# A change to a kernel

A Trainium2 kernel in raw Bass. Each change is traced through the code before it is run; then its result is given, and at the end why.

## The inputs

The reference program's inputs, by name, type and shape:

~~~text
x: float32 [8, 256, 256]
cond_64: float32 [8, 64]
fside_16xSxS_0: float32 [16, 256, 256]
mask_BxS_bk0: bool [8, 256]
L0_cond_wt: float32 [8, 256]
L0_cond_wg: float32 [8, 64]
L0_cond_w_gate: float32 [8, 256, 128]
L0_cond_w_up: float32 [8, 256, 128]
L0_cond_w_down: float32 [8, 128, 256]
L0_cond_sw_gate: float32 [256, 256]
L0_cond_sw_up: float32 [256, 256]
L0_cond_sw_down: float32 [256, 256]
L0_ffn_Wg: float32 [256, 8]
L0_ffn_bg: float32 [8]
L0_ffn_W1: float32 [8, 256, 512]
L0_ffn_b1: float32 [8, 512]
L0_ffn_W2: float32 [8, 512, 256]
L0_ffn_b2: float32 [8, 256]
L1_cond_g_in: float32 [256]
L1_cond_null_attn_bias: float32 [16]
L1_cond_Wq: float32 [256, 1024]
L1_cond_Wkv: float32 [256, 128]
L1_cond_Wo: float32 [1024, 256]
L1_cond_g_out: float32 [256]
L1_ffn_gate_w: float32 [16, 256]
L1_ffn_expert_bias: float32 [16]
L1_ffn_w1: float32 [16, 128, 256]
L1_ffn_b1: float32 [16, 128]
L1_ffn_w2: float32 [16, 256, 128]
L1_ffn_b2: float32 [16, 256]
L1_ffn_w3: float32 [16, 128, 256]
L1_ffn_b3: float32 [16, 128]
L1_ffn_sw1: float32 [256, 256]
L1_ffn_sb1: float32 [256]
L1_ffn_sw2: float32 [256, 256]
L1_ffn_sb2: float32 [256]
L1_ffn_sw3: float32 [256, 256]
L1_ffn_sb3: float32 [256]
~~~

## The kernel

This version passes the check below. Parts that the changes do not touch are left out, as marked.

~~~python
from contextlib import ExitStack
import concourse.bass as bass
from concourse import mybir
F32 = mybir.dt.float32
F16 = mybir.dt.float16
I32 = mybir.dt.int32
U32 = mybir.dt.uint32
U8 = mybir.dt.uint8
ALU = mybir.AluOpType
ACT = mybir.ActivationFunctionType
AX_X = mybir.AxisListType.X
P = 128
BATCH, SEQ, DIM = 8, 256, 256
TOKENS = BATCH * SEQ
TT = TOKENS // P
KD = DIM // P
PAIRS = 2 * TOKENS
RING = 4
ROWS = 8
PAIR = 2
DEEP = 3
ROWS_DEEP = 2 * PAIR * DEEP
HEADS, DH = 16, 64
# ... lines 24 to 30 left out
QUAD = 4
CHUNKS = 2
UNITS = CHUNKS * TT // QUAD
KEPT = 4
# ... lines 35 to 40 stand in the diff
    return not isinstance(s0, int) or 0 <= s0 + off < n
def wait(eng, sem, value):
    if not isinstance(value, int) or value > 0:
        eng.wait_ge(sem, value)
def steps(eng, n, body, lead, lag, first=RING, by=RING):
# ... lines 46 to 57 left out
    def __init__(self, sem, name, depth=RING, part_of=None):
# ... lines 59 to 67 left out
        self.before = list(ring.count)
# ... lines 69 to 71 left out
        self.after = list(ring.count)
class Stage:
    def __init__(self, sem, name, experts, src, loads, eps):
        self.name, self.E, self.NT, self.src, self.loads, self.eps = name, experts, slot_tiles(experts), src, loads, eps
        self.weights_loaded = sem(f"{name}_weights_loaded")
        self.tok_turned = sem(f"{name}_tok_turned")
        self.tokT_ready = sem(f"{name}_tokT_ready")
        self.logits_done = sem(f"{name}_logits_done")
        self.route_step = sem(f"{name}_route_step")
        self.exp_wanted = sem(f"{name}_exp_wanted")
        self.exp_done = sem(f"{name}_exp_done")
# ... lines 83 to 88 stand in the diff
        self.homed = sem(f"{name}_homed") if name == "d" else None
        self.routed = sem(f"{name}_routed")
        self.combined = sem(f"{name}_combined")
# ... lines 92 to 94 left out
        self.name, self.n, self.hw, self.hk, self.kind, self.st = name, n, hw, hk, kind, st
# ... lines 96 to 106 left out
class Shared:
    def __init__(self, sem, name, kept, per_quad, x_of, hT, parts, w_in, w_out, b_in):
# ... lines 109 to 111 left out
        self.part_ready = sem(f"{name}_part_ready")
        self.h_leaky = sem(f"{name}_h_leaky") if b_in is None else None
# ... lines 114 to 116 left out
    def parts_after(self, i):
        return 2 * min(i + 1, KEPT) + max(0, i + 1 - KEPT)
# ... lines 119 to 158 left out
def build(nc, io):
    ctx = ExitStack()
    with ctx:
        def sb(name, shape, dt=F32):
            return ctx.enter_context(nc.sbuf_tensor(name, shape, dt))
        def sem(name):
            return ctx.enter_context(nc.semaphore(name))
        def carve(region, sizes):
            at, parts = 0, []
# ... lines 168 to 181 left out
        a_xT = x2[:, :, :].rearrange("p t n -> p (t n)")
# ... lines 183 to 191 left out
        b_w1, b_w2, b_b1, b_b2 = carve(region_bd, [RING * 1024, 8192, 32, 2048])
        b_w1 = b_w1.rearrange("p (r n) -> p r n", r=RING)
        b_w2 = b_w2.rearrange("p (e k n) -> p e k n", e=8, k=4)
        b_b1 = b_b1.rearrange("p (e n) -> p e n", e=8)
        b_b2 = b_b2.rearrange("p (e n) -> p e n", e=8)
# ... lines 197 to 221 left out
        xT, hT = carve(inner, [DEEP * PAIR * DIM, RING * PAIR * P])
        logitsT = hT.rearrange("p (r n) -> p r n", r=2)
        xT = xT.rearrange("p (r i k n) -> p r i k n", r=DEEP, i=PAIR, k=KD)
        hT = hT.rearrange("p (r i n) -> p r i n", r=RING, i=PAIR)
        b_xT = b_xT.rearrange("p (r k n) -> p r k n", r=2, k=KD)
        b_hT = b_hT.rearrange("p (r n) -> p r n", r=RING)
# ... lines 228 to 233 stand in the diff
        ys = ys.rearrange("p (r n) -> p r n", r=RING)
        d_ys = gat.rearrange("p (r n) -> p r n", r=ROWS)
        gat = gat.rearrange("p (r c n) -> p r c n", r=RING, c=2)
# ... lines 237 to 267 left out
        ident = sb("ident", [P, P])
        before16 = sb("before16", [P, P], F16)
        ones16 = sb("ones16", [P, P], F16)
        iota_p16 = sb("iota_p16", [P, P], F16)
        iota_t = sb("iota_t", [P, 48])
        iota_128 = sb("iota_128", [P, 48])
        token_id1 = sb("token_id1", [P, 2, TT])
# ... lines 275 to 277 left out
        ones_f = sb("ones_f", [P, P])
        a_wt = sb("a_wt", [P, KD, 8])
        b_wg = sb("b_wg", [P, KD, 8])
        b_bg = sb("b_bg", [P, 8])
        d_gw = sb("d_gw", [P, KD, 16])
        d_eb = sb("d_eb", [P, 16])
        condT = sb("condT", [64, BATCH])
        a_wgT = sb("a_wgT", [64, 8])
        cg = sb("cg", [64, BATCH, 8])
        lg_g = sb("lg_g", [P, BATCH, 8])
        g_in = sb("g_in", [P, KD])
        d_sb2 = sb("d_sb2", [P, DIM])
        g_out = sb("g_out", [P, DIM])
        nvb = sb("nvb", [P, DH])
        nv2 = sb("nv2", [P, 1])
        nk2 = sb("nk2", [P, 1])
        nullb = sb("nullb", [P, HEADS])
        mask8 = sb("mask8", [P, BATCH, SEQ], U8)
# ... lines 296 to 305 left out
        psY = ctx.enter_context(nc.psum_tensor("psY", [P, 512], F32))
        psL = ctx.enter_context(nc.psum_tensor("psL", [P, 512], F32))
        psM = ctx.enter_context(nc.psum_tensor("psM", [P, 512], F32))
# ... lines 309 to 327 left out
        consts_made = sem("consts_made")
        first_loaded = sem("first_loaded")
        consts_loaded = sem("consts_loaded")
# ... lines 331 to 368 left out
        A = stage("a", 8, io["x"], 4, 1e-20)
        B = stage("b", 8, y0_dram, 3, 1e-9)
# ... lines 371 to 381 left out
        def shared(name, kept, per_quad, x_of, hT, parts, w_in, w_out, b_in):
# ... lines 383 to 385 left out
        a_xT = a_xT.rearrange("p (k t) -> p k t", k=KD)
# ... lines 387 to 391 left out
        A.shared = shared("as", A.tokT_ready, QUAD, a_x_of, a_hT, a_parts, a_sgu, a_sdown, None)
        B.shared = None
        D.shared = shared("ds", D.tokT_ready, QUAD // QT, d_x_of, d_hT, d_parts, d_s13, d_s2, d_sb13)
        B.token_ready, D.token_ready = A.combined, sem("d_token_ready")
        D.dispatched = Use(RingOf((rows_gathered_deep, ROWS, ROWS_DEEP)), 4 * BATCH)
        A.ffn, B.ffn, D.ffn = fA, fB, fD
# ... lines 398 to 405 left out
        class Experts:
# ... lines 407 to 409 left out
            def fetch(self, s0, o):
                if live(s0, o, self.f.n):
                    self.eng.reg_load(self.registers[o % self.depth], tile_expert[0:1, bass.ds(s0 + o, 1)])
            def of(self, o):
                return self.eng.snap(self.registers[o % self.depth], min_val=0, max_val=self.f.st.E - 1)
        def pe_turn_tokens(pe, st, rows, t, banks, u):
            wait(pe, st.tokT_ready, t - len(banks) + 1)
# ... lines 417 to 422 stand in the diff
                for t in range(QUAD * q, QUAD * q + QUAD):
# ... lines 424 to 441 stand in the diff
            pe.wait_ge(st.token_ready, t + 1)
            pe_turn_tokens(pe, st, xr[:, t % RING, :], t, router_x, t)
        def pe_router_logits(pe, st, w, t):
            pe.wait_ge(st.tokT_ready, t + 1)
            for k in range(KD):
# ... lines 447 to 455 stand in the diff
            oh_et = oh16[:, 0:n].rearrange("p (t e) -> p e t", e=st.E)
            pe.matmul(psM[:, 0:n], before16[:, :], oh_et, start=True, stop=True)
# ... lines 458 to 471 stand in the diff
            if 2 <= i < KEPT + 2:
                pe.wait_ge(sh.part_ready, sh.parts_after(i - 2))
            elif i >= KEPT + 2:
                pe.wait_ge(sh.h_ready, i - 1)
            for n, bank in enumerate((psH, psHT)):
                at = (n * CHUNKS + c) * P
                for k in range(KD):
                    last = pe.matmul(bank[:, c, :], sh.w_in[:, k, at:at + P], sh.x_of(k, q),
                                     start=(k == 0), stop=(k == KD - 1))
            last.then_inc(sh.h_mm, 1)
        def pe_shared_out(pe, sh, q):
            pe.wait_ge(sh.h_ready, CHUNKS * (q + 1))
            for i in range(QUAD):
                t = QUAD * q + i
# ... lines 486 to 489 left out
                last.then_inc(sh.y_mm, 1)
        def pe_route_and_shared(pe, st):
# ... lines 492 to 500 stand in the diff
                t = QUAD * q + i
                if t >= RING:
# ... lines 503 to 507 left out
        def pe_shared_rest_d(pe, sh):
            pe_shared_in(pe, sh, 4)
# ... lines 510 to 516 left out
        def pe_shared_rest_a(pe, sh):
            def turns(first, last):
                pe.wait_ge(sh.y_out, QUAD * turns_behind[first])
# ... lines 520 to 523 left out
            def out(q):
                wait(pe, B.tokT_ready, turned_before[q])
# ... lines 526 to 542 left out
        def act_shared_keep(act, sh, i):
            c = i % CHUNKS
            act.wait_ge(sh.h_mm, i + 1)
            for n, bank in enumerate((psH, psHT)):
                part = sh.parts[:, i, n, :]
                if sh.b_in is None:
                    nc.scalar.copy(part, bank[:, c, :]).then_inc(sh.part_ready, 1)
                else:
                    nc.scalar.activation(part, bank[:, c, :], ACT.Identity, bias=sh.b_in[:, n * CHUNKS + c:n * CHUNKS + c + 1]
                                         ).then_inc(sh.part_ready, 1)
# ... lines 553 to 582 left out
        def dve_shared_kept(dve, sh, i):
            q, c = i // CHUNKS, i % CHUNKS
            gate, up = sh.parts[:, i, 0, :], sh.parts[:, i, 1, :]
            dve.wait_ge(sh.part_ready, sh.gated_after(i))
# ... lines 587 to 591 left out
        def dve_shared_new(dve, sh, i):
            q, c = i // CHUNKS, i % CHUNKS
            gate, up, inner, own = psH[:, c, :], psHT[:, c, :], sh.hT[:, q % 2, c, :], sh.parts[:, i - KEPT, 0, :]
            dve.wait_ge(sh.y_mm, QUAD * (q - 1))
            if sh.b_in is None:
                dve.wait_ge(sh.h_ready, i - KEPT + 1)
                dve.wait_ge(sh.h_mm, i + 1)
                at = KEPT + 2 * (i - KEPT)
                nc.vector.tensor_scalar(own, gate, 0.01, None, ALU.mult).then_inc(sh.h_leaky, 1)
                dve.wait_ge(sh.h_leaky, at + 1)
                nc.vector.tensor_tensor(own, own, gate, ALU.max).then_inc(sh.h_leaky, 1)
                dve.wait_ge(sh.h_leaky, at + 2)
                nc.vector.tensor_tensor(inner, own, up, ALU.mult).then_inc(sh.h_ready, 1)
            else:
                dve.wait_ge(sh.part_ready, sh.gated_after(i))
                nc.vector.scalar_tensor_tensor(out=inner, in0=up, scalar=sh.b_in[:, CHUNKS + c:CHUNKS + c + 1], in1=own,
                                               op0=ALU.add, op1=ALU.mult).then_inc(sh.h_ready, 1)
        def pe_ffn_pairs(pe, f):
            experts = Experts(pe, f)
            def turn(p):
                wait(pe, f.xT_ready, p - DEEP + 1)
# ... lines 613 to 617 left out
            def products_in(p):
                pe.wait_ge(f.xT_ready, p + 1)
                wait(pe, f.h_ready, p - DEEP + 1)
# ... lines 621 to 627 left out
            def products_out(p):
# ... lines 629 to 633 left out
                last.then_inc(f.y_mm, 1)
                for t in f.tiles(p + 1):
                    experts.fetch(0, t)
# ... lines 637 to 642 stand in the diff
                if p + 1 < f.outs:
                    turn(p + 1)
                if p < f.outs:
# ... lines 646 to 683 left out
        def load_broadcast(eng, dst, name, s):
            ap = dst.rearrange("p a n -> p (a n)") if dst.ndim == 3 else dst
            eng.dma_start(ap, io[name].to_broadcast([P, io[name].shape[1]])).then_inc(s, 16)
        def act_router_quads(act, st):
            def logits(q):
                act.wait_ge(logitsT_done, q + 1)
                if q >= 2:
                    act.wait_ge(st.logits_done, QUAD * (q - 1))
                nc.scalar.copy(logitsT[0:st.E, q % 2, :], psH[0:st.E, q % 2, :]).then_inc(logitsT_ready, 1)
            for t in range(TT):
                act.wait_ge(st.tok_turned, t + 1)
# ... lines 695 to 701 stand in the diff
                for t in f.tiles(p):
                    experts.fetch(0, t)
            def place_w(p):
                wait(act, f.h_mm, p - DEEP + 1)
                for t in f.tiles(p):
                    nc.scalar.copy(f.w_ring[:, t % (DEEP * PAIR), :], f.w_of(experts.of(t))).then_inc(f.w_ready, 1)
            def copy_x(p):
                n = len(f.tiles(p))
                act.wait_ge(f.turned, p + 1)
                wait(act, f.h_mm, p - DEEP + 1)
                nc.scalar.copy(xT[:, p % DEEP, 0:n, :, :], pair_x[p % DEEP][:, 0:n, :, :]).then_inc(f.xT_ready, 1)
            def gate(p):
# ... lines 714 to 716 left out
                if f.kind == "leaky":
                    nc.scalar.mul(hT[:, p % RING, 0:n, :], pair_h[p % DEEP][:, 0:n, 0, :], 0.01).then_inc(f.h_pre, 1)
                else:
                    for t in f.tiles(p):
# ... lines 721 to 732 stand in the diff
            for p in range(f.outs):
                if p + 2 < f.outs:
                    copy_x(p + 2)
                fetch(p + 3)
# ... lines 737 to 739 left out
                if f.st is D and p in KEPT_AT:
                    act_shared_silu(act, D.shared, KEPT_AT.index(p))
# ... lines 742 to 788 left out
        def dve_ffn_pairs(dve, f):
# ... lines 790 to 805 left out
            def results(p):
                n, stored = len(f.tiles(p)), f.st.slots_stored
                dve.wait_ge(f.y_mm, p + 1)
                if f.st is D:
                    dst = d_ys[:, PAIR * (p % RING):PAIR * (p % RING) + n, :]
# ... lines 811 to 813 left out
                else:
                    dst = ys[:, PAIR * (p % 2):PAIR * (p % 2) + n, :]
                    if p >= 2:
                        wait_dma(dve, stored, 0, p - 2)
                if f.b_out is None:
                    nc.vector.tensor_copy(dst, pair_y[p % 2][:, 0:n, :]).then_inc(f.y_out, 1)
# ... lines 820 to 824 left out
            def fetch(p):
                if f.b_out is not None:
                    for t in f.tiles(p):
                        experts.fetch(0, t)
            def homes(p):
                for t in f.tiles(p):
                    dve.wait_ge(*rows_landed(f, 0, t))
                n, t, at = len(f.tiles(p)), PAIR * p, PAIR * p % ROWS
                ids = d_rows[:, at:at + n, DIM:DIM + 1].rearrange("p r o -> p (r o)")
                nc.vector.tensor_tensor(home_f[:, t:t + n], ids, inv_c[:, 0, t:t + n], ALU.mult).then_inc(D.homed, 1)
# ... lines 835 to 848 left out
        def dve_route(dve, st):
            E, NT, n = st.E, st.NT, TT * st.E
            count = [0]
            def done(ins):
                count[0] += 1
                ins.then_inc(st.route_step, 1)
                dve.wait_ge(st.route_step, count[0])
            def te(ap):
                return ap[:, 0:n].rearrange("p (t e) -> p t e", e=E)
            def et(ap):
                return ap[:, 0:n].rearrange("p (e t) -> p e t", e=E)
            def as_te(ap):
                return ap[:, 0:n].rearrange("p (e t) -> p t e", e=E)
            def per_token(ap):
                return ap.unsqueeze(2).to_broadcast([P, TT, E])
            v = nc.vector
            lg, key, tmp, oh1, oh2, sc = (te(a) for a in (rt_lg, rt_key, rt_tmp, rt_oh1, rt_oh2, rt_sc))
# ... lines 866 to 872 stand in the diff
            if st is A:
                lb = lg.rearrange("p (b i) e -> p b i e", i=QT)
                pb = psL[:, 0:n].rearrange("p (b i e) -> p b i e", i=QT, e=E)
                for i in range(QT):
                    done(v.tensor_tensor(lb[:, :, i, :], pb[:, :, i, :], lg_g[:, :, :], ALU.add))
            else:
                done(v.tensor_tensor(lg, lps, b_bg[:, :].unsqueeze(1).to_broadcast([P, TT, E]), ALU.add))
            key = lg
            rank = rank8[:, 16 - E:16].unsqueeze(1).to_broadcast([P, TT, E])
# ... lines 882 to 890 left out
            v.tensor_tensor(oh16[:, 0:n].rearrange("p (t e) -> p t e", e=E), oh1, oh2, ALU.add).then_inc(st.onehot_ready, 1)
# ... lines 892 to 903 left out
            done(v.tensor_tensor_scan(end_e, ones_f[:, 0:E], nt_e, 0.0, ALU.mult, ALU.add))
# ... lines 905 to 907 left out
            done(v.tensor_tensor(et(rt_pos), et(rt_pos), base_e.unsqueeze(2).to_broadcast([P, E, TT]), ALU.add))
            chosen = rt_tmp[:, 0:2 * n].rearrange("p (c t e) -> p c t e", c=2, e=E)
            done(v.tensor_tensor(chosen, rt_both[:, :, 0:n].rearrange("p c (t e) -> p c t e", e=E),
                                 as_te(rt_pos).unsqueeze(1).to_broadcast([P, 2, TT, E]), ALU.mult))
            done(v.tensor_reduce(slot_f, chosen.rearrange("p c t e -> p (c t) e"), AX_X, ALU.add))
            slot_i = slot_u[:, :]
# ... lines 914 to 927 stand in the diff
            both, ids, second = home_f[:, 0:NT], psL[:, 0:NT], psL[:, 64:64 + NT]
            if st is B:
                done(v.tensor_copy(both, ids))
                done(v.tensor_tensor(both, both, second, ALU.add))
                ids = both
            v.tensor_scalar(inv[:, 0:NT], ids, -1.0, 0.0, ALU.add, ALU.max).then_inc(st.routed, 1)
            spare = rt_pos[0:1, 0:NT]
            cmp = gat_flat[0:1, 0:NT * (E - 1)].rearrange("p (t e) -> p t e", e=E - 1)
            done(v.tensor_tensor(cmp, end_e[0:1, 0:E - 1].unsqueeze(1).to_broadcast([1, NT, E - 1]),
                                 iota_t[0:1, 0:NT].unsqueeze(2).to_broadcast([1, NT, E - 1]), ALU.is_le))
            done(v.tensor_reduce(spare, cmp, AX_X, ALU.add))
            v.tensor_copy(tile_expert[0:1, 0:NT], spare).then_inc(st.routed, 1)
# ... lines 940 to 959 left out
            dve.wait_ge(st.routed, st.all_routed)
        def act_route(act, st):
# ... lines 962 to 967 stand in the diff
                pool.wait_ge(st.routed, 1)
                if st is B:
                    wait_dmas(pool, st.token_stored)
            for t in range(first, last):
                if st is B and t >= ROWS:
                    pool.wait_ge(f.turned, t - ROWS + 1)
                elif st is A and t >= ROWS_DEEP:
                    pool.wait_ge(f.turned, (t - ROWS_DEEP) // PAIR + 1)
                landed, _ = rows_landed(f, 0, t)
# ... lines 977 to 992 left out
        def sp_load_rows(sp, st):
# ... lines 994 to 996 left out
            at = [sp.alloc_register(f"{f.name}_start{r}") for r in range(RING)]
# ... lines 998 to 1005 left out
        def sp_combine(sp, st):
            def load(t):
                sp.dma_start(gat[:, t % RING, :, :], pair_rows(st, t)).then_inc(st.gathered.sems[t % RING], 16)
            def store(t):
                sp.wait_ge(st.combined, t + 1)
                sp.dma_start(dram_tile(io["out"], t), xr[:, t % RING, :]).then_inc(out_stored.sems[t % RING], 16)
# ... lines 1012 to 1023 left out
        def pool_slots(pool, st, between=None):
# ... lines 1025 to 1045 left out
        def sp_store_slots(sp, st):
            f, tiles = st.ffn, by_tile(st.slot_dram).rearrange("t p d -> p t d")
            for p in range(f.outs):
                n, at = len(f.tiles(p)), PAIR * (p % 2)
# ... lines 1050 to 1076 left out
        def pe_scores(pe, p, j, b):
# ... lines 1078 to 1081 left out
            for i, (a, z) in enumerate(((0, KEYS0), (KEYS0, KEYS))):
                for o in range(2):
                    half = slice(DH * o, DH * o + DH)
# ... lines 1085 to 1094 left out
        def pe_sum(pe, p, j, b):
# ... lines 1096 to 1100 left out
            for n, keys, queries in ((0, 0, slice(0, SEQ)), (1, 1, slice(P, SEQ))):
                at = slice(n * SEQ, n * SEQ + queries.stop - queries.start)
# ... lines 1103 to 1152 left out
        def pe_z_counts(pe, b, bank):
# ... lines 1154 to 1165 left out
            last = pe.matmul(bank[:, 0:32].rearrange("p (i e) -> p i e", i=QT), ones16[:, :], earlier, start=False, stop=True,
                             skip_group_check=True)
# ... lines 1168 to 1178 left out
        def pe_dispatch_end(pe):
            sh = D.shared
            pe_z_logits(pe, BATCH - 2, psX)
            pe.wait_ge(D.weights_loaded, D.loads)
# ... lines 1183 to 1217 left out
                    pe_out(pe, p - 1, (j - 1) % NPAIR, b - (j == 0))
        def batches(eng, batch):
            for b in range(BATCH):
# ... lines 1221 to 1227 stand in the diff
            pe_queries(pe, 1, 1, 0, 0)
            pe_scores(pe, 0, 0, 0)
            batches(pe, pe_batch)
            pe_sum(pe, NPAIR * BATCH - 1, NPAIR - 1, BATCH - 1)
            pe_out(pe, NPAIR * BATCH - 1, NPAIR - 1, BATCH - 1)
        def act_rowsT(act, b, odd):
            act.wait_ge(C.xn_turned, b + 1)
            wait(act, C.kv_mm, b - 1)
            for k in range(KD):
                nc.scalar.activation(c_xnT[:, odd, k, :], rows_x[:, k, :, :].rearrange("p i n -> p (i n)"), ACT.Identity,
                                     scale=g_in[:, k:k + 1]).then_inc(C.xnT_ready, 1)
        def act_mask(act, b):
            wait(act, C.bm_ready, 16 * b)
            m = mask8[:, bass.ds(b, 1), :].rearrange("p o n -> p (o n)")
            for dst, src in ((c_mp[:, 1:KEYS0], m[:, 0:P]), (c_mp[:, KEYS0 + 1:KEYS], m)):
                nc.scalar.activation(dst, src, ACT.Copy, scale=-HIDDEN_KEY, bias=HIDDEN_KEY).then_inc(C.mask_ready, 1)
        def act_queries(act, k, j, new):
# ... lines 1245 to 1248 left out
            nc.scalar.mul(c_qr[:, j % 2, a:z], psY[:, a:z], -(float(DH) ** -0.5)).then_inc(C.qr_ready, 1)
        def act_exp(act, p, j, o):
            act.wait_ge(C.score_ready, 2 * p + o + 1)
            wait(act, C.p_turned, 2 * p + o - 1)
            for i, (a, z) in enumerate(((0, KEYS0), (KEYS0, KEYS))):
                nc.scalar.activation(c_p[:, o, a:z], c_sc[:, o, a:z], ACT.Exp, scale=-1.0,
                                     bias=c_min[:, o, i:i + 1], accum_out=c_sum[:, j % 2, o, i:i + 1]
# ... lines 1256 to 1260 left out
        def act_zT(act, b):
            act.wait_ge(D.tok_turned, b + 1)
            nc.scalar.copy(acc[:, QT * b:QT * b + QT, :].rearrange("p i n -> p (i n)"), psX[:, :]).then_inc(D.tokT_ready, 1)
# ... lines 1264 to 1273 left out
        def act_batch(act, b, odd, first, last):
            for j in range(NPAIR):
# ... lines 1276 to 1287 left out
                if j == 2 and b >= 2:
                    act_zT(act, b - 2)
# ... lines 1290 to 1296 stand in the diff
            act_queries(act, 1, 1, True)
            act_exp(act, 0, 0, 0)
# ... lines 1299 to 1389 left out
        def dve_key(dve, b, bank):
            dve.wait_ge(D.logits_done, b + 1)
            dve_settled(dve)
            logits = bank[:, 0:32].rearrange("p (i e) -> p i e", i=QT)
# ... lines 1394 to 1714 left out
        def pool_biases(pool, t):
# ... lines 1716 to 1718 left out
            if n in (0, 1):
                a = (0, KEYS0)[n]
                pool.tensor_copy(c_bias[:, :, a:a + 1].rearrange("p h o -> p (h o)"), nullb[:, :]).then_inc(C.bias_ready, 1)
# ... lines 1722 to 1748 left out
        def sp_load_d(sp):
            sp.wait_ge(fB.y_out, B.NT)
            for dst, name in ((d_w13, "d_w13"), (d_w2, "d_w2"), (d_s13, "d_s13"), (d_s2, "d_s2"), (d_sb13, "d_sb13"), (d_b13, "d_b13")):
                sp.dma_start(dst, io[name]).then_inc(D.weights_loaded, 16)
# ... lines 1753 to 1755 left out
            sp.dma_start(first_rows, stage_zero.unsqueeze(1).to_broadcast([P, 16, ZROW])).then_inc(D.weights_loaded, 16)
# ... lines 1757 to 1763 left out
        def weighted(st, c, u, t, dst, base):
            return nc.vector.scalar_tensor_tensor(out=dst, in0=gat[:, u, c, :], scalar=gates[:, c, t:t + 1], in1=base,
                                                  op0=ALU.mult, op1=ALU.add)
# ... lines 1767 to 1772 stand in the diff
        @block.sync
        def _(sp):
            x_tiles = io["x"].rearrange("(t p) d -> p t d", p=P)
# ... lines 1776 to 1785 stand in the diff
            sp_store_tokens(sp, A, store_y0)
            sp.wait_ge(fB.turned, RING)
            sp.dma_start(x2[:, :, :], x_tiles).then_inc(x_loaded, 16)
            for n, (dst, name) in enumerate(((c_wq, "c_wq"), (c_wkk, "c_wkk"), (c_wvv, "c_wvv"), (c_wo, "c_wo"))):
                sp.wait_ge(fB.turned, 2 * RING + 2 * n)
                sp.dma_start(dst, io[name]).then_inc(C.loaded, 16)
            bias = io["fside"].rearrange("h (i p) j -> i p h j", p=P)
            sp.dma_start(c_bias[:, :, 1:KEYS0], bias[0, :, :, 0:P]).then_inc(C.loaded, 16)
            sp.wait_ge(fB.turned, 4 * RING)
            sp.dma_start(c_bias[:, :, KEYS0 + 1:KEYS], bias[1]).then_inc(C.loaded, 16)
# ... lines 1796 to 1819 stand in the diff
            act_ffn_pairs(act, fD)
            act_shared_rest_d(act, D.shared)
        n_consts = 16 * (len(small) + len(spread))
        cond_step = sem("cond_step")
        @block.gpsimd
        def _(pool):
            pool.memset(ident[:, :], 0.0).then_inc(consts_made, 1)
            pool.memset(ones_f[:, :], 1.0).then_inc(consts_made, 1)
            pool.memset(minus_half[:, :], -0.5).then_inc(consts_made, 1)
            pool.memset(ones16[:, :], 1.0).then_inc(consts_made, 1)
            pool.memset(not_first[:, :, :], 1.0).then_inc(consts_made, 1)
            pool.iota(iota_p16[:, :], [[1, P]], base=0, channel_multiplier=0, allow_small_or_imprecise_dtypes=True).then_inc(consts_made, 1)
            pool.iota(iota_t[:, :], [[1, 48]], base=0, channel_multiplier=0, allow_small_or_imprecise_dtypes=True).then_inc(consts_made, 1)
            pool.iota(iota_128[:, :], [[P, 48]], base=0, channel_multiplier=0, allow_small_or_imprecise_dtypes=True).then_inc(consts_made, 1)
            pool.iota(token_id1[:, :, :], [[0, 2], [P, TT]], base=1, channel_multiplier=1, allow_small_or_imprecise_dtypes=True).then_inc(consts_made, 1)
            pool.iota(past_row[:, :], [[P, 48]], base=PAIRS + 1, channel_multiplier=1, allow_small_or_imprecise_dtypes=True).then_inc(consts_made, 1)
            pool.iota(rank8[:, :], [[-1, 16]], base=16, channel_multiplier=0, allow_small_or_imprecise_dtypes=True).then_inc(consts_made, 1)
            pool.iota(id_d[:, :, :], [[TOKENS, 2], [P, TT]], base=1, channel_multiplier=1, allow_small_or_imprecise_dtypes=True).then_inc(consts_made, 1)
            pool.iota(region_of[:, :], [[TOKENS, 16]], base=0, channel_multiplier=0, allow_small_or_imprecise_dtypes=True).then_inc(consts_made, 1)
            pool.iota(tile_col[:, 0:1], [[0, 1]], base=0, channel_multiplier=1, allow_small_or_imprecise_dtypes=True).then_inc(consts_made, 1)
            pool.iota(tile_col[:, 1:2], [[0, 1]], base=0, channel_multiplier=P, allow_small_or_imprecise_dtypes=True).then_inc(consts_made, 1)
            pool.memset(prev16[:, :], 0.0).then_inc(consts_made, 1)
            pool.wait_ge(consts_made, 16)
            pool.affine_select(out=ident[:, :], in_=ident[:, :], compare_op=ALU.not_equal, fill=1.0, base=0,
                               pattern=[[-1, P]], channel_multiplier=1).then_inc(consts_made, 1)
            pool.affine_select(out=before16[:, :], in_=ones16[:, :], compare_op=ALU.is_gt, fill=0.0, base=0,
                               pattern=[[1, P]], channel_multiplier=-1).then_inc(consts_made, 1)
            pool.memset(not_first[:, :, 0:1], 0.0).then_inc(consts_made, 1)
            pool_gather_rows(pool, A, 0, ROWS)
            pool_gather_rows(pool, A, ROWS, A.NT)
            pool_gather_results(pool, A)
            pool_gather_rows(pool, B, 0, ROWS)
            pool_slots(pool, B, pool_biases)
            pool_attention(pool)
            pool_scatter_results(pool, D)
# ... lines 1855 to 1876 stand in the diff
            pe.wait_ge(fA.y_out, fA.outs)
            pe_ffn_b(pe, fB)
            pe.wait_ge(fB.y_out, B.NT)
# ... lines 1880 to 1883 left out
            pe.wait_ge(D.shared.part_ready, D.shared.parts_after(KEPT - 1))
# ... lines 1885 to 1888 left out
        def _(dve):
            dve.wait_ge(first_loaded, 16 * len(first))
            for b in range(BATCH):
                last = nc.vector.tensor_scalar(cg[:, b, :], a_wgT[:, :], condT[:, b:b + 1], None, ALU.mult)
            last.then_inc(cond_step, 1)
            dve.wait_ge(cond_step, 2)
            nc.vector.tensor_copy(lg_g[:, :, :].rearrange("p b e -> p (b e)"), psM[:, 0:64]).then_inc(cond_step, 1)
            dve.wait_ge(cond_step, 3)
            dve.wait_ge(consts_made, n_made)
            dve_route(dve, A)
            dve_ffn_pairs(dve, fA)
            def combine_a(first, last):
                for t in range(first, last):
                    u = t % RING
                    wait_dma(dve, A.gathered, t - u, u)
                    dve.wait_ge(A.shared.y_out, t + 1)
                    wait(dve, B.tok_turned, t - RING + 1)
                    wait_slot_free(dve, B.token_stored, t - u, u)
                    weighted(A, 0, u, t, xr[:, u, :], acc[:, t, :]).then_inc(A.combine_step, 1)
                    dve.wait_ge(A.combine_step, t + 1)
                    weighted(A, 1, u, t, xr[:, u, :], xr[:, u, :]).then_inc(A.combined, 1)
# ... lines 1910 to 1919 left out
            dve.wait_ge(consts_loaded, n_consts)
# ... lines 1921 to 2019 left out
def kernel(**inputs):
# ... lines 2021 to 2024 left out
    arrays, io = {}, {}
    for name, a in layout(inputs).items():
        arrays[f"in_{name}"] = a
        io[name] = nc.dram_tensor(f"in_{name}", a.shape, mybir.dt.from_np(a.dtype), kind="ExternalInput").ap()
    io["out"] = nc.dram_tensor("out", (TOKENS, DIM), F32, kind="ExternalOutput").ap()
# ... lines 2030 to 2032 left out
~~~

## The check

Each version is built for the chip and then run in the instruction-level simulator with its race detector on. The run must end, and the outputs must be finite and agree with the reference within bounds. A version can fail by a data race, a semaphore race, a deadlock, NaN or inf, wrong values, a read of memory that it has not written, or a refusal by the build. The simulator fills memory that was never written with NaN and refuses most reads of bytes that still belong to an earlier tile.

## Change 1, to the kernel above

~~~diff
--- before.py
+++ after.py
@@ -35,6 +35,7 @@
 ZROW = DIM + 8
 KEPT_AT = (5, 7, 9, 11)
 EARLY = 8
+FIRST_ROWS = 16
 def slot_tiles(experts):
     return (PAIRS - experts) // P + experts
 def live(s0, off, n):
@@ -83,6 +84,9 @@
         self.onehot_ready = sem(f"{name}_onehot_ready")
         self.prefix_done = sem(f"{name}_prefix_done")
         self.eqrow_ready = sem(f"{name}_eqrow_ready") if name != "d" else None
+        self.rowf_ready = sem(f"{name}_rowf_ready") if name != "d" else None
+        self.eq_ready = sem(f"{name}_eq_ready") if name != "d" else None
+        self.eqrow_other = sem(f"{name}_eqrow_other") if name != "d" else None
         self.inv_done = sem(f"{name}_inv_done") if name != "d" else None
         self.psx_read = sem(f"{name}_psx_read") if name == "d" else None
         self.dest_ready = sem(f"{name}_dest_ready") if name == "d" else None
@@ -228,6 +232,7 @@
         xrT = xrT.rearrange("p (r k n) -> p r k n", r=2, k=KD)
         gat_flat = gat
         rt_lg, rt_key, rt_tmp, rt_oh1, rt_oh2, rt_sc, rt_pos, rt_small = carve(gat, [256] * 8)
+        row_f = rt_small[:, 160:192]
         rt_both = gat[:, 3 * 256:5 * 256].rearrange("p (c n) -> p c n", c=2)
         eq_tile = ys[:, 0:768].bitcast(F16)
         eq_row = work[:, 0:TT * P].bitcast(F16).rearrange("p (k n) -> p k n", k=2 * TT)
@@ -417,6 +422,14 @@
             for k in range(KD):
                 last = pe.transpose(banks[u % len(banks)][:, k, :], rows[:, k * P:(k + 1) * P], ident[:, :])
             last.then_inc(st.tok_turned, 1)
+        def pe_warm(pe):
+            pe.wait_ge(consts_made, 2)
+            for _ in range(8):
+                pe.matmul(psM[:, 0:P], ones_f[:, :], ones_f[:, :], start=True, stop=True)
+        def pe_cond_logits(pe):
+            pe.wait_ge(cond_step, 1)
+            pe.matmul(psM[:, 0:64], ones_f[0:64, :], cg[:, :, :].rearrange("p b e -> p (b e)"), start=True, stop=True
+                      ).then_inc(cond_step, 1)
         def pe_router_quads(pe, st, w):
             def turn_back(q):
                 pe.wait_ge(logitsT_ready, q + 1)
@@ -424,18 +437,30 @@
                     at = (t % QUAD) * P
                     pe.transpose(psL[:, t * st.E:(t + 1) * st.E], logitsT[0:st.E, q % 2, at:at + P], ident[0:st.E, 0:st.E]
                                  ).then_inc(st.logits_done, 1)
+            def direct(q):
+                for t in range(QUAD * q, QUAD * q + QUAD):
+                    pe.wait_ge(st.tokT_ready, t + 1)
+                    for k in range(KD):
+                        last = pe.matmul(psL[:, t * st.E:(t + 1) * st.E], a_xT[:, k, t * P:(t + 1) * P], w[:, k, :],
+                                         start=(k == 0), stop=(k == KD - 1))
+                    last.then_inc(st.logits_done, 1)
             quads = TT // QUAD
-            for q in range(quads + 2):
+            for q in range(quads + 1):
                 if q < quads:
                     pe.wait_ge(x_chunk.sems[q], 16)
                 for t in range(QUAD * q, min(QUAD * q + QUAD, TT)):
                     pe_turn_tokens(pe, st, acc[:, t, :], t, quad_x, t)
-                if 1 <= q <= quads:
+                if q == 1:
+                    pe.wait_ge(first_loaded, 16 * len(first))
+                    pe_cond_logits(pe)
+                if 1 <= q < quads:
                     pe.wait_ge(st.tokT_ready, QUAD * q)
                     for k in range(KD):
                         last = pe.matmul(psH[0:st.E, (q - 1) % 2, :], w[:, k, :],
                                          st.shared.x_of(k, q - 1), start=(k == 0), stop=(k == KD - 1))
                     last.then_inc(logitsT_done, 1)
+                if q == quads:
+                    direct(q - 1)
                 if q >= 2:
                     turn_back(q - 2)
         def pe_router_turn(pe, st, t):
@@ -447,9 +472,6 @@
                 last = pe.matmul(psL[:, t * st.E:(t + 1) * st.E], xrT[:, t % 2, k, :], w[:, k, :],
                                  start=(k == 0), stop=(k == KD - 1))
             last.then_inc(st.logits_done, 1)
-        def pe_keep_clock(pe, n):
-            for _ in range(n):
-                pe.transpose(psY[:, 0:P], ident[:, :], ident[:, :])
         def pe_counts(pe, st):
             n = TT * st.E
             pe.wait_ge(st.onehot_ready, 1)
@@ -458,14 +480,20 @@
             pe.matmul(psM[:, n:2 * n], ones16[:, :], oh_et, start=True, stop=True).then_inc(st.prefix_done, 1)
         def pe_invert(pe, st):
             eq = eq_tile[:, 0:2 * TT * st.NT].rearrange("p (k a) -> p k a", a=st.NT)
-            for k in range(2 * TT):
-                if k % QUAD == 0:
-                    pe.wait_ge(st.eqrow_ready, k // QUAD + 1)
-                at = 64 * (k // TT) if st is B else 0
-                last = pe.matmul(psL[:, at:at + st.NT], eq_row[:, k, :], eq[:, k, :], start=(k == 0), stop=(k % TT == TT - 1),
-                                 skip_group_check=True)
+            half, seen = FIRST_ROWS // QUAD, set()
+            for q in (0, 1, 4, 2, 5, 6, 3, 7):
+                if q < half:
+                    pe.wait_ge(st.eq_ready, 1)
+                    pe.wait_ge(st.eqrow_other, 2 * q + 2)
+                else:
+                    pe.wait_ge(st.eq_ready, 2)
+                    pe.wait_ge(st.eqrow_ready, q - half + 1)
+                for k in range(QUAD * q, QUAD * q + QUAD):
+                    at = 64 * (k // TT) if st is B else 0
+                    last = pe.matmul(psL[:, at:at + st.NT], eq_row[:, k, :], eq[:, k, :], start=at not in seen,
+                                     stop=k == 2 * TT - 1 or (st is B and k == TT - 1), skip_group_check=True)
+                    seen.add(at)
             last.then_inc(st.inv_done, 1)
-            pe_keep_clock(pe, 28)
         def pe_shared_in(pe, sh, i):
             q, c = i // CHUNKS, i % CHUNKS
             pe.wait_ge(sh.kept, sh.per_quad * (q + 1))
@@ -492,9 +520,10 @@
             sh = st.shared
             pe_shared_in(pe, sh, 0)
             pe_counts(pe, st)
-            for i in range(1, KEPT):
-                pe_shared_in(pe, sh, i)
+            pe_shared_in(pe, sh, 1)
+            pe_shared_in(pe, sh, 2)
             pe_invert(pe, st)
+            pe_shared_in(pe, sh, 3)
         def pe_shared_last(pe, sh, q):
             pe.wait_ge(sh.h_ready, CHUNKS * (q + 1))
             for i in range(QUAD):
@@ -637,6 +666,8 @@
             for t in f.tiles(0):
                 experts.fetch(0, t)
             turn(0)
+            if f.st is A:
+                pe.wait_ge(A.shared.part_ready, A.shared.parts_after(KEPT - 1))
             products_in(0)
             turn(1)
             for p in range(1, f.outs + 2):
@@ -695,7 +726,6 @@
                 nc.scalar.copy(a_xT[:, :, t * P:(t + 1) * P], quad_x[t % QUAD]).then_inc(st.tokT_ready, 1)
                 if t >= QUAD and t % QUAD == QUAD - 1:
                     logits(t // QUAD - 1)
-            logits(TT // QUAD - 1)
         def act_ffn_pairs(act, f):
             experts = Experts(act, f, 2 * RING)
             def fetch(p):
@@ -721,12 +751,15 @@
                         nc.scalar.activation(hT[:, p % RING, t % PAIR, :], pair_h[p % DEEP][:, t % PAIR, 0, :], ACT.Silu,
                                              bias=f.b_in(0, experts.of(t))).then_inc(f.h_pre, 1)
             act.wait_ge(f.st.routed, f.st.tables)
-            for p in range(DEEP):
-                fetch(p)
+            fetch(0)
             if f.st is D:
                 wait_dmas(act, D.dispatched)
             place_w(0)
+            if f.st is A:
+                act_shared_keep(act, A.shared, KEPT - 1)
+            fetch(1)
             copy_x(0)
+            fetch(2)
             place_w(1)
             copy_x(1)
             place_w(2)
@@ -866,7 +899,6 @@
             best, w1, w2, den = (rt_small[:, i * TT:(i + 1) * TT] for i in range(4))
             c_e, nt_e, end_e, base_e = (rt_small[:, 64 + i * 16:64 + i * 16 + E] for i in range(4))
             half = rt_small[:, 128:160]
-            row_f = rt_small[:, 160:192]
             slot_f = rt_small[:, 192:224]
             dve.wait_ge(st.logits_done, TT)
             lps = psL[:, 0:n].rearrange("p (t e) -> p t e", e=E)
@@ -914,14 +946,18 @@
             done(v.tensor_copy(slot_i, slot_f))
             low = half.bitcast(I32)
             done(v.tensor_scalar(low, slot_i.bitcast(I32), P - 1, None, ALU.bitwise_and))
-            done(v.tensor_copy(row_f, low))
+            v.tensor_copy(row_f, low).then_inc(st.rowf_ready, 1)
+            dve.wait_ge(st.rowf_ready, 1)
             done(v.tensor_tensor(slot_f, slot_f, row_f, ALU.subtract))
             eq = eq_tile[:, 0:2 * TT * NT].rearrange("p (k a) -> p k a", a=NT)
-            done(v.tensor_tensor(eq, slot_f.unsqueeze(2).to_broadcast([P, 2 * TT, NT]),
-                                 iota_128[:, 0:NT].unsqueeze(1).to_broadcast([P, 2 * TT, NT]), ALU.is_equal))
-            done(v.tensor_tensor(eq, eq, token_id1[:, :, :].rearrange("p c t -> p (c t)").unsqueeze(2).to_broadcast([P, 2 * TT, NT]),
-                                 ALU.mult))
-            for k in range(0, 2 * TT, QUAD):
+            ids = token_id1[:, :, :].rearrange("p c t -> p (c t)")
+            for c in range(2):
+                ks = slice(c * TT, (c + 1) * TT)
+                done(v.tensor_tensor(eq[:, ks, :], slot_f[:, ks].unsqueeze(2).to_broadcast([P, TT, NT]),
+                                     iota_128[:, 0:NT].unsqueeze(1).to_broadcast([P, TT, NT]), ALU.is_equal))
+                v.tensor_tensor(eq[:, ks, :], eq[:, ks, :], ids[:, ks].unsqueeze(2).to_broadcast([P, TT, NT]), ALU.mult
+                                ).then_inc(st.eq_ready, 1)
+            for k in range(FIRST_ROWS, 2 * TT, QUAD):
                 v.tensor_tensor(eq_row[:, k:k + QUAD, :], row_f[:, k:k + QUAD].unsqueeze(2).to_broadcast([P, QUAD, P]),
                                 iota_p16[:, :].unsqueeze(1).to_broadcast([P, QUAD, P]), ALU.is_equal).then_inc(st.eqrow_ready, 1)
             dve.wait_ge(st.inv_done, 1)
@@ -962,6 +998,15 @@
             n = TT * st.E
             act.wait_ge(st.exp_wanted, 1)
             nc.scalar.activation(rt_sc[:, 0:n], rt_sc[:, 0:n], ACT.Exp, scale=0.5 if st is A else 0.2).then_inc(st.exp_done, 1)
+        def act_rows(act, st):
+            act.wait_ge(st.rowf_ready, 1)
+            for q in range(FIRST_ROWS // QUAD):
+                quad = eq_row[:, QUAD * q:QUAD * q + QUAD, :]
+                for k in range(QUAD * q, QUAD * q + QUAD):
+                    last = nc.scalar.activation(eq_row[:, k, :], iota_p16[:, :], ACT.Square, scale=-1.0, bias=row_f[:, k:k + 1])
+                last.then_inc(st.eqrow_other, 1)
+                act.wait_ge(st.eqrow_other, 2 * q + 1)
+                nc.scalar.activation(quad, quad, ACT.Relu, scale=-1.0, bias=1.0).then_inc(st.eqrow_other, 1)
         def pool_gather_rows(pool, st, first, last):
             f = st.ffn
             if first == 0:
@@ -1221,7 +1266,6 @@
                 batch(eng, b, b % 2, b == 0, b == BATCH - 1)
         def pe_attention(pe):
             pe_null(pe)
-            pe_keep_clock(pe, 64)
             pe_rows(pe, 0)
             pe_kv(pe, 0, 0)
             pe_queries(pe, 0, 0, 0, 0)
@@ -1290,7 +1334,6 @@
                 if j == 7 and last:
                     act_zT(act, b - 1)
         def act_attention(act):
-            nc.scalar.activation(a_wgT[:, :], a_wgT[:, :], ACT.Exp)
             act_rowsT(act, 0, 0)
             act_mask(act, 0)
             act_queries(act, 0, 0, True)
@@ -1767,6 +1810,9 @@
         block = ctx.enter_context(nc.Block())
         out_stored = Use(tokens_stored, TT)
         first = [(a_wt, "a_wt"), (condT, "condT"), (a_wgT, "a_wgT")]
+        small = [(b_wg, "b_wg"), (d_gw, "d_gw"), (g_in, "g_in"),
+                 (nv2, "nv2"), (nk2, "nk2")]
+        spread = [(b_bg, "b_bg"), (d_eb, "d_eb"), (g_out, "g_out"), (d_sb2, "d_sb2"), (nvb, "nvb"), (nullb, "nullb"), (mask8, "mask")]
         def load_all(eng, pairs, s):
             for dst, name in pairs:
                 eng.dma_start(dst[:], io[name]).then_inc(s, 16)
@@ -1776,10 +1822,14 @@
             for q in range(TT // QUAD):
                 sp.dma_start(acc[:, q * QUAD:(q + 1) * QUAD, :], x_tiles[:, q * QUAD:(q + 1) * QUAD, :]
                              ).then_inc(x_chunk.sems[q], 16)
-                if q == 0:
-                    load_all(sp, first, first_loaded)
             for dst, name in ((a_sgu, "a_sgu"), (a_sdown, "a_sdown"), (a_gu, "a_gu"), (a_down, "a_down")):
                 sp.dma_start(dst, io[name]).then_inc(A.weights_loaded, 16)
+            load_all(sp, small, consts_loaded)
+            for dst, name in spread:
+                load_broadcast(sp, dst[:], name, consts_loaded)
+            sp.dma_start(b_w2, io["b_w2"]).then_inc(B.weights_loaded, 16)
+            sp.dma_start(b_b1, io["b_b1"]).then_inc(B.weights_loaded, 16)
+            load_broadcast(sp, b_b2, "b_b2", B.weights_loaded)
             def store_y0(s0, u):
                 sp.dma_start(dram_tile(y0_dram, s0 + u), xr[:, u, :]).then_inc(B.token_stored.sems[u], 16)
             sp_store_slots(sp, A)
@@ -1796,24 +1846,19 @@
             sp_attention(sp)
             sp_load_rows(sp, D)
             sp_combine(sp, D)
-        small = [(b_wg, "b_wg"), (d_gw, "d_gw"), (g_in, "g_in"),
-                 (nv2, "nv2"), (nk2, "nk2")]
-        spread = [(b_bg, "b_bg"), (d_eb, "d_eb"), (g_out, "g_out"), (d_sb2, "d_sb2"), (nvb, "nvb"), (nullb, "nullb"), (mask8, "mask")]
         @block.scalar
         def _(act):
+            load_all(act, first, first_loaded)
             act_router_quads(act, A)
-            load_all(act, small, consts_loaded)
-            for dst, name in spread:
-                load_broadcast(act, dst[:], name, consts_loaded)
-            act.dma_start(b_w2, io["b_w2"]).then_inc(B.weights_loaded, 16)
-            act.dma_start(b_b1, io["b_b1"]).then_inc(B.weights_loaded, 16)
-            load_broadcast(act, b_b2, "b_b2", B.weights_loaded)
             act_route(act, A)
-            for i in range(KEPT):
-                act_shared_keep(act, A.shared, i)
+            act_shared_keep(act, A.shared, 0)
+            act_shared_keep(act, A.shared, 1)
+            act_rows(act, A)
+            act_shared_keep(act, A.shared, 2)
             act_ffn_pairs(act, fA)
             act_shared_rest_a(act, A.shared)
             act_route(act, B)
+            act_rows(act, B)
             act_ffn_b(act, fB)
             act_attention(act)
             act_dispatch_end(act)
@@ -1855,22 +1900,17 @@
         n_made = 19
         @block.tensor
         def _(pe):
+            pe_warm(pe)
             pe.wait_ge(consts_made, n_made)
-            pe.wait_ge(first_loaded, 16 * len(first))
             pe_router_quads(pe, A, a_wt)
-            pe.wait_ge(cond_step, 1)
-            pe.matmul(psM[:, 0:64], ones_f[0:64, :], cg[:, :, :].rearrange("p b e -> p (b e)"), start=True, stop=True
-                      ).then_inc(cond_step, 1)
             pe.wait_ge(A.weights_loaded, A.loads)
             pe_route_and_shared(pe, A)
             pe.wait_ge(A.routed, 2)
-            pe.wait_ge(A.shared.part_ready, A.shared.parts_after(KEPT - 1))
             pe_ffn_pairs(pe, fA)
             pe.wait_ge(fA.y_out, fA.outs)
             pe.wait_ge(consts_loaded, n_consts)
             pe_shared_rest_a(pe, A.shared)
             pe_counts(pe, B)
-            pe_keep_clock(pe, 56)
             pe_invert(pe, B)
             pe.wait_ge(B.weights_loaded, B.loads)
             pe.wait_ge(B.routed, 3)
~~~

### Trace

1. Hunks in diff order.
 - `FIRST_ROWS = 16`; three new semaphores per A/B stage: `rowf_ready`, `eq_ready`, `eqrow_other`.
 - `row_f` moves out of `dve_route` to build scope, with the same bytes `rt_small[:, 160:192]` in `gat`.
 - `pe_warm` (8 matmuls into psM) and `pe_cond_logits` (psM[:, 0:64]) are new; `pe_router_quads` gains `direct` for quad 3, into psL.
 - `pe_keep_clock` goes, with its psY writes.
 - `pe_invert` takes quads in the order 0,1,4,2,5,6,3,7, with new start/stop flags on psL.
 - `pe_route_and_shared` puts the inversion before shared unit 3; the `part_ready` wait moves into `pe_ffn_pairs`.
 - ACT drops `logits(3)`, reorders fetches and `act_shared_keep(3)`, and gains `act_rows`, which builds eq_row rows 0..15.
 - DVE splits `eq` into two halves and builds only rows 16..31.
 - Loads move: `first` to the ACT queue, constants and B weights to SP. A warming Exp on `a_wgT` goes.

2. Warm-up. PE waits `consts_made` ≥ 2. Pool's first two increments are the memsets of `ident` and `ones_f`, so `ones_f` is written at count 2 if Pool completes in order; the Trainium skill describes the GpSimd queue as strict FIFO. The printed increments total 16 + 3 = 19 = `n_made`, all from Pool. psM[:, 0:128] is next written by `pe_cond_logits` on PE itself, and DVE reads psM only after `cond_step` 2. Closed.

3. Router, by hand. q=0 turns t=0..3. q=1 turns 4..7, then waits `first_loaded` 48, runs the condition matmul and matmul(0), giving `logitsT_done` 1. q=2 does matmul(1) and `turn_back(0)`, giving `logits_done` 4. q=3 does matmul(2) and `turn_back(1)`, giving 8. q=4 does `direct(3)`, giving 12, then `turn_back(2)`, giving 16. ACT calls logits(0), (1), (2) at t=7, 11, 15; logits(2) waits `logits_done` ≥ 4, met by `turn_back(0)`, whose reads freed slot 0. `direct` at t=15 waits `tokT_ready` 16; ACT's copy of t=15 precedes logits(2). DVE waits 16. No cycle.

4. Does `direct` with `start=True` on psL damage the logits? It clears bits, not data. Each token's two matmuls (k=0, k=1) are adjacent, so no open group is cut, and the transposes do not accumulate. Closed for the router.

5. Moved condition matmul: DVE needs `first_loaded` 48 and then gives `cond_step` 1; PE waits for that at q=1, and its own increment makes 2, which DVE awaits. ACT issued the loads before its router loop. No cycle.

6. `act_rows`. Row k: Square(row − iota), values 0..16129, finite in F16, zero only on the match, at least 1 otherwise. Relu(1 − value) then gives 1 or 0. `row_f` is written by DVE before `rowf_ready`, and `iota_p16` is covered because DVE had waited `n_made`. Quad q: the last Square gives 2q+1, the wait is 2q+1, Relu gives 2q+2. PE waits `2 * q + 2`: 2, 4, 6, 8 for q=0..3. `bias=row_f[:, k:k + 1]` is a legal [P,1] pointer; `bias=1.0` is an immediate form the skill allows.

7. DVE side. `eq_ready` reaches 1 after the c=0 half (k 0..15) and 2 after c=1. `eqrow_ready` gets four increments for k=16,20,24,28; PE waits `q - half + 1` = 1..4 for q=4..7. DVE and ACT write disjoint rows. Later reuse of `gat` and `eq_row` by DVE follows `inv_done`, which follows all PE reads, which follow all ACT work. Counts agree.

8. Order of ACT and PE in stage A. PE: in0, counts, in1, in2, invert, in3. ACT: keep0, keep1, act_rows, keep2, then `routed`, place_w(0), keep3. in2 waits `part_ready` 2 (keep0); in3 waits 4 (keep1). Invert needs act_rows, which needs DVE after counts; keep2 needs in2, issued before invert. keep3 needs in3, which comes after invert and does not wait on ACT beyond keep1. PE's `turn(0)` precedes the wait for 8 parts, and keep3 precedes copy_x(0), so no cycle. Whether `pair_x[0]` shares psH or psHT, which keep3 still reads, stands in left-out lines.

9. Moved loads. `small` and `spread` go to tensors mostly shown as separate `sb` allocations. `b_w2`, `b_b1`, `b_b2` lie in `region_bd`; they now land during the router. The router's printed buffers include acc, a_xT (in x2), logitsT (in inner) and lg_g. The placement of `region_bd` is left out, so no finding.

10. `pe_invert` for stage A. `at` is 0 for every k, `seen` is empty only at k=0, so one start at k=0 and one stop at k=31, the last processed. All 32 products accumulate in psL[:, 0:39]. Correct.

11. `pe_invert` for stage B. `at = 64 * (k // TT) if st is B else 0`, with TT=16: quads 0..3 go to columns 0.., quads 4..7 to columns 64... Flag: `start=at not in seen`.
 - q=0: k=0 at 0, start. k=1..3 accumulate.
 - q=1: k=4..7 accumulate at 0.
 - q=4: k=16, at=64, 64 not in `seen`, start=True. k=17..19 accumulate at 64.
 - q=2: k=8, at=0, start=False.
 Does the start at k=16 touch columns 0..? psL is `[P, 512]` F32, 2 KiB per partition, one bank. The Trainium skill's PSUM page states that a matmul opening a group clears the written bits of the whole 2 KiB bank on the quadrants it writes, not just its own columns, and that the first group's next accumulating matmul then overwrites its partial sum, without error. Output here covers all 128 partitions, so all quadrants are cleared.
 So k=8 overwrites psL[:, 0:NT], dropping k=0..7. k=9..15 then accumulate onto k=8. The old code avoided this with `start=(k == 0)`: k=16 found its bits already cleared and overwrote.

12. Does something absorb the loss? DVE does `done(v.tensor_copy(both, ids))`, then adds `second`. With token tiles 0..7 missing from choice 0, their slots hold id 0, and `inv` = max(0 − 1, 0) = 0. Those slots gather token row 0. `slot_i` is computed apart from this, so the first choices of tokens 0..1023 collect expert outputs for token 0. Everything stays finite and in range, and the PE order is program order, so this occurs on every schedule. `skip_group_check=True` takes these matmuls out of the group check.

13. Removed warmers: `pe_keep_clock` products and the Exp result on `a_wgT` are not read in the printed lines; no wait or increment went with them.

14. Weighing. The certain fault is the second `start` in psL during stage B's inversion: half of B's first-choice slot table is lost, silently. The placements of `pair_x` and `region_bd` are only open possibilities; no deadlock or illegal operand turned up. The run is forecast to end with finite but wrong outputs.

Verdict before the run: it gives wrong values (chance of passing: 4 in 100).

### Result

The version produced NaN or inf.

~~~text
NonfiniteError: b_pairs has 32768 nan elements, 50%
~~~

## Trying a fix

Step 11 found it: the second `start` in psL, at k=16 of stage B. The message's 65536 elements of `b_pairs` match one [128, 2, 256] gather; 32768 is likely its first choice, never stored because those ids were lost. Only k=0 may start.

~~~diff
--- before.py
+++ after.py
@@ -481,5 +481,5 @@
         def pe_invert(pe, st):
             eq = eq_tile[:, 0:2 * TT * st.NT].rearrange("p (k a) -> p k a", a=st.NT)
-            half, seen = FIRST_ROWS // QUAD, set()
+            half = FIRST_ROWS // QUAD
             for q in (0, 1, 4, 2, 5, 6, 3, 7):
                 if q < half:
@@ -491,7 +491,6 @@
                 for k in range(QUAD * q, QUAD * q + QUAD):
                     at = 64 * (k // TT) if st is B else 0
-                    last = pe.matmul(psL[:, at:at + st.NT], eq_row[:, k, :], eq[:, k, :], start=at not in seen,
+                    last = pe.matmul(psL[:, at:at + st.NT], eq_row[:, k, :], eq[:, k, :], start=(k == 0),
                                      stop=k == 2 * TT - 1 or (st is B and k == TT - 1), skip_group_check=True)
-                    seen.add(at)
             last.then_inc(st.inv_done, 1)
         def pe_shared_in(pe, sh, i):
~~~

The product of k=0 is issued first and clears the bank once. At k=16 columns 64 onward have clear bits, so it overwrites, and k=8 then adds to k=0..7. Columns stay disjoint, and no count or byte moves. Stage A is unchanged. The remaining risk is a later fault in left-out lines, such as the placement of `region_bd`, that the NaN hid. Chance of passing: 90 in 100.

The patched version passed the check.

The pass confirms that a single start at k=0 cures the fault; the patched version was not run on a chip. It keeps the quad order, `act_rows` and the split of `eq`, adds no wait and gives up none of the change. That the missing elements are the first choice of a [128, 2, 256] gather remains a guess, marked likely, at B's left-out load.

## Why change 1 failed

The deciding rule is the Trainium skill's on PSUM: a starting matmul clears the written bits of the whole 2 KiB bank in the quadrants that it writes, so groups that are open there at once may have a start only on the first matmul issued there. Before the change `start=(k == 0)` and the ascending order of k protected these lines: one start, and each group finished before the next began.

A chip would be harmed: the skill reports this loss as measured on trn2, with no error raised. Unwritten rows there would hold old bytes rather than the simulator's NaN (not run).

The trace in hindsight. Steps 10 and 11 stand. The error is in step 12, which says "Everything stays finite and in range" and "the first choices of tokens 0..1023 collect expert outputs for token 0". It assumed that stage B's pair results are fetched by slot through `slot_i`, a path not traced for B.

The printed code pointed elsewhere. `sp_combine`, printed only for D, loads `pair_rows(st, t)`, with no slot index printed; B's load is left out. B runs `pool_slots(pool, B, pool_biases)`, where A runs `pool_gather_results(pool, A)`. `past_row` starts at `PAIRS + 1`, which suggests a place beyond the pairs for empty slots. Asking who writes each pair row once an id is missing points to rows that may stay unwritten, which the check fills with NaN. Step 14 carried the error into "finite but wrong outputs".

To carry over. When accumulation groups sharing a PSUM bank and quadrants are interleaved, allow a start only on the first matmul issued there. When ids that drive stores are lost, check whether the rows they should have named are left unwritten before forecasting finite wrong values.
